# A change to a kernel

A Trainium2 kernel in raw Bass. Each change is traced through the code before it is run; then its result is given, and at the end why.

## The inputs

From the reference program:

~~~python
kernel_name = 'mk_recurrent_d1_jaxref_r8_1110f9'
~~~

The reference program's inputs, by name, type and shape:

~~~text
L0_attn_hidden_states: float32 [4, 512, 256]
L0_attn_qkv_w: float32 [3072, 256]
L0_attn_g_w: float32 [2048, 256]
L0_attn_b_w: float32 [16, 256]
L0_attn_gk_w: float32 [16, 256]
L0_attn_conv_w: float32 [3072, 4]
L0_attn_out_norm_w: float32 [128]
L0_attn_o_w: float32 [256, 2048]
L0_ffn_w1: float32 [704, 256]
L0_ffn_w2: float32 [704, 256]
L0_ffn_w3: float32 [256, 704]
~~~

## The kernel

This version passes the check below. Parts that the changes do not touch are left out, as marked.

~~~python
from contextlib import ExitStack
import concourse.bass as bass
from concourse import mybir
F32 = mybir.dt.float32
BF16 = mybir.dt.bfloat16
I32 = mybir.dt.int32
ALU = mybir.AluOpType
ACT = mybir.ActivationFunctionType
AX = mybir.AxisListType
P = 128
NB = 4
HG = 4
NC = 4
SEQ = NC * P
NG = 4
NI = NB * NG
D = 256
KD = D // P
F = 704
FM = 6
FR = F - (FM - 1) * P
# ... lines 22 to 25 left out
C_ID, C_STR, C_ONES = 0, 128, 256
C_ALL = 384
# ... lines 28 to 30 left out
C_DRAM = C_EYE + SEQ
AT = (0, 3, 1, 2)
STEPS = 31
class Count:
    def __init__(self, sem, per, step=1, start=0):
        self.sem, self.per, self.step, self.start = sem, per, step, start
    def after(self, n, k):
        return (n * self.per + k) * self.step + self.start
def wait(eng, count, n, k):
    v = count.after(n, k)
    if not isinstance(v, int) or v > count.start:
# ... lines 42 to 58 stand in the diff
FREED = {"P": ("raw", 6), "SK0": ("nk", 1), "GR0": ("gh", 1), "TV0": ("vn", 1), "TK0": ("kn", 1), "GT0": ("gr", 1),
         "E": ("e", 4), "OT": ("ot", 4), "OUT": ("acc", 4), "SQ0": ("nq", 1), "QK": ("pt", 4), "QR": ("eq", 3),
         "G": ("gate", 4)}
BANKS = 3
def parts_of(stage):
    name = stage.rstrip("0123456789")
    j = int(stage[len(name):] or 0)
    if name[0] in "LR":
        return name, j, -1 if name[0] == "R" and j == NC - 1 else 0
    return name, j, -1 if name in BACK else 1
def ring():
# ... lines 70 to 80 left out
def bodies(eng, name_, stages, before={}, after={}, last={}):
    def body(k, parity):
        for stage in ORDER[name_]:
# ... lines 84 to 87 left out
            if isinstance(n, int) and n == NI - 1 and shift == -1 and stage in last:
                last[stage]()
            if not (isinstance(n, int) and not 0 <= n < NI):
                stages[name](n, (parity + shift) % 2, j)
            elif n == NI and stage in after:
                after[stage]()
    for k in range(-1, NI + 1):
        body(k, k % 2)
RSQRT_STEPS = 3 + 3 * NEWTON
def rsqrt_steps(dve, sem, done, x, h, y, t):
    dve.wait_ge(sem, done)
    dve.tensor_scalar(h, x, -0.5, None, ALU.mult).then_inc(sem, 1)
    dve.tensor_scalar(y.bitcast(I32), x.bitcast(I32), 1, None, ALU.arith_shift_right).then_inc(sem, 1)
    dve.wait_ge(sem, done + 2)
    dve.tensor_scalar(y.bitcast(I32), y.bitcast(I32), -1.0, RSQRT_SEED, ALU.mult, ALU.add).then_inc(sem, 1)
    for i in range(NEWTON):
        dve.wait_ge(sem, done + 3 + 3 * i)
        dve.tensor_tensor(t, y, y, ALU.mult).then_inc(sem, 1)
        dve.wait_ge(sem, done + 4 + 3 * i)
        dve.tensor_tensor(t, t, h, ALU.mult).then_inc(sem, 1)
        dve.wait_ge(sem, done + 5 + 3 * i)
        dve.scalar_tensor_tensor(y, t, 1.5, y, ALU.add, ALU.mult).then_inc(sem, 1)
def attention_kernel(nc, x, wa, cw, bgk, wo, onw, w1t, w2t, w3t, cst, rows, diag, tri_d, out):
    ctx = ExitStack()
    with ctx:
        def sb(name, shape, dt=F32):
            return ctx.enter_context(nc.sbuf_tensor(name, shape, dt))
        def two(name, cols, dt=F32):
            return [sb(f"{name}{j}", [P, cols], dt) for j in range(2)]
        xnT = sb("xnT", [P, KD, NB * SEQ])
        acc = sb("acc", [P, NB * NC * D])
        cs = sb("cs", [P, C_ALL])
        cau = sb("cau", [P, P], BF16)
        idb = sb("idb", [P, P], BF16)
        one3 = sb("one3", [P, P], BF16)
        HX = sb("HX", [P, NC, P], BF16)
        GX = sb("GX", [P, NC, HG * P], BF16)
        eG, eGC, wK = sb("eG", [P, NI * 16]), sb("eGC", [P, NI * 16]), sb("wK", [P, NI * 16])
        wv = sb("wv", [P, 1])
        KT, Kn, Vn = two("KT", SEQ), two("Kn", SEQ), two("Vn", SEQ)
        QT, SG, BP, PT = two("QT", 4 * SEQ), two("SG", 4 * SEQ), two("BP", 4 * SEQ), two("PT", 4 * SEQ)
        rk, eq2, so = two("rk", NC), two("eq2", 16), two("so", 16)
        wk, sR, dec = two("wk", 16), two("sR", 16), two("dec", 16)
        T32, T64, U = sb("T32", [P, 2 * SEQ]), sb("T64", [P, 2 * SEQ]), two("U", 4 * SEQ)
        OB = sb("OB", [P, 4 * SEQ])
        wt = sb("wt", [P, 6, KD, P])
        wot = sb("wot", [P, HG, D])
        cwt = sb("cwt", [P, 6, 4])
        taps4 = sb("taps4", [P, 4 * SEQ])
        xr, cacc = ([taps4[:, (2 * a + j) * SEQ:(2 * a + j + 1) * SEQ] for j in range(2)] for a in range(2))
        th = two("th", SEQ)
        sqr = two("sqr", SEQ)
# ... lines 140 to 146 stand in the diff
        blkB, blkU, blkt = sb("blkB", [P, 32, 32]), sb("blkU", [P, 16, 32]), sb("blkt", [P, 144])
        newton = [sqr[0][:, 16 * j:16 * j + 16] for j in range(4)]
        kx, fx, fo = sb("kx", [P, NC]), sb("fx", [P, 16]), sb("fo", [P, 16])
        nhalf = sb("nhalf", [P, 16])
        banks = [ctx.enter_context(nc.psum_tensor(f"bank{j}", [P, 512], F32)) for j in range(8)]
        bX, bZ, bO, bY, bS = banks[3:8]
        def sem(name):
            return ctx.enter_context(nc.semaphore(name))
        def heads(t, c=None):
            a = t[:, :] if c is None else t[:, c * SEQ:(c + 1) * SEQ]
            return a.rearrange("p (h t) -> p h t", h=HG)
        def halves(t, c, odd, w):
            a = t[:, c * SEQ:(c + 1) * SEQ] if not isinstance(t, bass.AP) else t
            return a.rearrange("p (g a u) -> p g a u", a=2, u=w)[:, :, odd, :]
        def each(v, n=P):
            return v.unsqueeze(2).to_broadcast([P, v.shape[1], n])
        ident = cs[:, C_ID:C_ID + P]
        X = [QT[t // 8][:, (t % 8) * D:(t % 8 + 1) * D] for t in range(16)]
# ... lines 165 to 167 left out
        rowf = BP[0][:, 0:512]
        rest = BP[0][:, 512:1024]
        rowp = BP[1][:, 0:768].bitcast(BF16).rearrange("p (q a t) -> p q a t", q=4, a=3)
        c0 = PT[0][:, 0:C_END - C_ALL]
        bgs = BP[1][:, 1024:1088].rearrange("p (k o) -> p k o", k=KD)
        with nc.Block() as block:
# ... lines 174 to 179 left out
            def _(sp):
                xv = x.rearrange("(n t p) d -> n p t d", p=P, n=4)
                for j in range(4):
                    half = QT[j // 2][:, (j % 2) * 4 * D:(j % 2 + 1) * 4 * D]
                    sp.dma_start(half.rearrange("p (t d) -> p t d", d=D), xv[j]).then_inc(s_x[j], 16)
                sp.dma_start(cs[:, :], cst[:, 0:C_ALL]).then_inc(s_c, 16)
# ... lines 186 to 190 left out
            def _(pool):
                for t in (T32, X32, X64, HX, GX):
                    pool.memset(t[:], 0.0).then_inc(s_init, 1)
                pool.memset(acc[:, :], 0.0).then_inc(s_init, 1)
                pool.memset(T64[:, :], 0.0).then_inc(s_init, 1)
                for t in U:
# ... lines 197 to 200 left out
                for c in range(NC):
# ... lines 202 to 207 left out
            def _(dve):
# ... lines 209 to 217 left out
                tx, th_, ty, tt = (t[:, :] for t in newton)
                dve.tensor_scalar(tx, var, 1e-5, None, ALU.add).then_inc(s_ln, 1)
                rsqrt_steps(dve, s_ln, 33, tx, th_, ty, tt)
                for t in range(16):
                    if t == 0:
                        dve.wait_ge(s_ln, 33 + RSQRT_STEPS)
                    dve.tensor_scalar(X[t], X[t], mv[:, 2 * t:2 * t + 1], ty[:, t:t + 1],
                                      ALU.subtract, ALU.mult).then_inc(s_ln, 1)
# ... lines 226 to 230 left out
            def _(act):
                for q in range(0, 8, 2):
                    act.wait_ge(s_xt, q + 1)
                    act.copy(xnT[:, q // 4, (q % 4) * 512:(q % 4 + 1) * 512], banks[q][:, :]).then_inc(s_xte, 1)
            @block.tensor
            def _(pe):
                pe.wait_ge(s_c, 32)
                for q in range(8):
                    kk, tq = q // 4, q % 4
                    pe.wait_ge(s_ln, 33 + RSQRT_STEPS + 4 * tq + 4)
                    for j in range(4):
                        mm = pe.transpose(banks[q][:, j * P:(j + 1) * P], X[4 * tq + j][:, kk * P:(kk + 1) * P], ident)
                    mm.then_inc(s_xt, 1)
        FP = FM * P
        raw = [U[0][:, 0:KD * F], wt[:].rearrange("p t k o -> p (t k o)")[:, 0:KD * F]]
        w3 = [t[:, j * D:(j + 1) * D] for t in (KT[0], Kn[0], Vn[0]) for j in range(2)]
        w12 = [SG[0][:, j * KD * FP // 2:(j + 1) * KD * FP // 2].bitcast(BF16).rearrange("p (k f) -> p k f", k=KD) for j in range(2)]
        parts = [t[:, :].bitcast(BF16).rearrange("p (k t) -> p k t", k=KD) for t in (QT[0], BP[0], PT[0])]
        sums, thr, nthr = sqr[0][:, 0:6], sqr[0][:, 16:19], sqr[0][:, 32:35]
        hid = [t[:, j * SEQ:(j + 1) * SEQ] for t in (QT[1], PT[1]) for j in range(3)]
        f_w, f_sum, f_q, f_lo = (sem(x) for x in ("ffn_w_loaded", "abs_sums", "ternary_steps", "split_low"))
        f_up, f_th, f_hid, f_dn = (sem(x) for x in ("up_ready", "up_tanh", "hidden_ready", "down_ready"))
        def up(pe, b, m):
# ... lines 254 to 256 left out
            for w in range(2):
                for kk in range(KD):
                    for a in range(3):
                        mm = pe.matmul(banks[3 + 3 * w + m % 2][:, :], w12[w][:, kk, m * P:(m + 1) * P],
                                       parts[a][:, kk, bass.ds(b * SEQ, SEQ)],
                                       start=(kk == 0 and a == 0), stop=(kk == KD - 1 and a == 2))
            mm.then_inc(f_up, 1)
        def up_tanh(act, b, m):
            act.wait_ge(f_up, b * FM + m + 1)
            act.wait_ge(f_hid, b * FM + (m or 1))
            act.activation(th[m % 2][:, :], banks[3 + m % 2][:, :], ACT.Tanh, scale=0.5).then_inc(f_th, 1)
        def hidden(dve, b, m):
            dve.wait_ge(f_th, b * FM + m + 1)
            dve.wait_ge(f_dn, b * NC + 1)
            dve.scalar_tensor_tensor(hid[m], th[m % 2][:, :], 1.0, banks[6 + m % 2][:, :],
                                     ALU.add, ALU.mult).then_inc(f_hid, 1)
# ... lines 273 to 279 stand in the diff
        for name, per in dict(wkv=1, wq=1, wg=1, cl=1, wol=1, rowl=6, dgw=4, dgr=1, eye=1, tuw=1, ur=8).items():
            C[name] = Count(sem(name + "_dma"), per, 16)
        def bank(name):
            return banks[RING_AT[name] % BANKS]
        def wait_bank(pe, name, n):
            j, m = RING_AT[name] - BANKS, n
            while True:
                if j < 0:
                    j, m = j + len(RING), m - 1
                    if isinstance(m, int) and m < 0:
# ... lines 290 to 292 left out
                if here and isinstance(m, int):
                    here = 2 <= m < NI + 2 if use[3] else m < NI
# ... lines 295 to 298 left out
        def split(pool, q):
            b, kk = q // KD, q % KD
            def go():
                if q == 0:
                    wait(pool, C["o"], NI - 2, 4)
                    wait(pool, C["proj"], NI - 1, NT)
                r = xnT[:, kk, b * SEQ:(b + 1) * SEQ]
                for j in range(3):
                    part = parts[j][:, kk, b * SEQ:(b + 1) * SEQ]
                    if j:
                        pool.wait_ge(f_lo, 5 * q + 2 * j)
                    pool.tensor_copy(part, r).then_inc(f_lo, 1)
                    if j < 2:
                        pool.wait_ge(f_lo, 5 * q + 2 * j + 1)
                        pool.tensor_tensor(r, r, part, ALU.subtract).then_inc(f_lo, 1)
            return go
        with nc.Block() as block:
            @block.tensor
            def _(pe):
                def project(n, p, t):
# ... lines 319 to 322 left out
                    for kk in range(KD):
                        mm = pe.matmul(bank(name)[:, :], wt[:, t if t < 6 else t - 4, kk, :], xnT[:, kk, bass.ds((n // NG) * SEQ, SEQ)],
                                       start=(kk == 0), stop=(kk == KD - 1))
                    mm.then_inc(C["proj"].sem, 1)
                def gram(n, p, _):
                    wait(pe, C["silu"], n, 1)
                    wait_bank(pe, "GR0", n)
                    for c in range(NC):
                        kc = KT[p][:, c * P:(c + 1) * P]
                        mm = pe.matmul(bank("GR0")[:, c * P:(c + 1) * P], kc, kc, start=True, stop=True)
                    mm.then_inc(C["grp"].sem, 1)
                def gram_t(n, p, _):
                    wait(pe, C["gh"], n, 1)
                    wait_bank(pe, "GT0", n)
                    for c in range(NC):
                        mm = pe.transpose(bank("GT0")[:, c * P:(c + 1) * P], gsb[:, c * P:(c + 1) * P], ident)
                    mm.then_inc(C["gtp"].sem, 1)
                def rows_of(src, ready, k, name, done):
                    def go(n, p, _):
# ... lines 342 to 344 left out
                        for c in range(NC):
                            mm = pe.transpose(bank(name)[:, c * P:(c + 1) * P], t[:, c * P:(c + 1) * P], ident)
                        mm.then_inc(C[done].sem, 1)
                    return go
                def stats_k(n, p, _):
                    wait(pe, C["sq"], n, 1)
                    wait_bank(pe, "SK0", n)
                    for c in range(NC):
                        mm = pe.matmul(bank("SK0")[:, c:c + 1], sqr[1][:, c * P:(c + 1) * P], cs[:, C_ONES:C_ONES + 1],
                                       start=True, stop=True)
                    mm.then_inc(C["stat"].sem, 1)
                def stats_q(n, p, c):
                    wait(pe, C["sq"], n, 2 + c)
                    if c == 0:
                        wait_bank(pe, "SQ0", n)
                    for h in range(HG):
                        mm = pe.matmul(bank("SQ0")[:, 4 * c + h:4 * c + h + 1], sqr[c % 2][:, h * P:(h + 1) * P],
                                       cs[:, C_ONES:C_ONES + 1], start=True, stop=True)
                    mm.then_inc(C["sqp"].sem, 1)
# ... lines 364 to 377 left out
                def out_t(n, p, c):
                    wait(pe, C["fs"], n, c + 1)
                    wait_bank(pe, f"OT{c}", n + 2)
                    for h in range(HG):
                        o = c * SEQ + h * P
                        mm = pe.transpose(bank(f"OT{c}")[:, h * P:(h + 1) * P], OB[:, o:o + P], ident)
                    mm.then_inc(C["otp"].sem, 1)
                def out_proj(n, p, c):
                    wait(pe, C["ot"], n, c + 1)
                    wait(pe, C["wol"], n, 1)
                    wait_bank(pe, f"OUT{c}", n + 2)
                    for h in range(HG):
# ... lines 390 to 441 stand in the diff
                        mm = pe.matmul(bY[:, h * P:(h + 1) * P], heads(U[p], c)[:, h, :], rhs, start=True, stop=True)
                    mm.then_inc(C["y"].sem, 1)
                def rc(n, p, c):
                    wait(pe, C["ye"], n, c + 1)
                    wait(pe, C["pt"], n, c + 1)
                    if c:
                        wait(pe, C["qt"], n, c)
                    else:
                        wait(pe, C["oe"], n, 0)
                    for h in range(HG):
                        if c:
                            pe.matmul(bO[:, h * P:(h + 1) * P], heads(QT[p], c)[:, h, :], S[:, h * P:(h + 1) * P],
                                      start=True, stop=False)
                        mm = pe.matmul(bO[:, h * P:(h + 1) * P], heads(PT[p], c)[:, h, :], RY[:, h * P:(h + 1) * P],
                                       start=(c == 0), stop=True)
                    mm.then_inc(C["o"].sem, 1)
                def rd(n, p, c):
# ... lines 459 to 462 left out
                    for h in range(HG):
                        mm = pe.matmul(bS[:, h * P:(h + 1) * P], Kh[c % 2][:, h * P:(h + 1) * P], RY[:, h * P:(h + 1) * P],
                                       start=True, stop=True)
                    mm.then_inc(C["su"].sem, 1)
                def scalars():
                    for t in range(16):
                        for kk in range(KD):
                            mm = pe.matmul(bX[:, 32 * t:32 * t + 32], xnT[:, kk, t * P:(t + 1) * P], bgs[:, kk, :],
                                           start=(kk == 0), stop=(kk == KD - 1))
                    mm.then_inc(s_z, 1)
                def cumsums():
                    pe.wait_ge(s_g, 8)
                    pe.matmul(bZ[:, 0:256], c0[:, C_TRI - C_ALL:C_TRI - C_ALL + P], gl, start=True, stop=True)
                    pe.matmul(bZ[:, 256:512], cs[:, C_ONES:C_ONES + P], gl, start=True, stop=True).then_inc(s_cum, 1)
                def transpose_rows():
                    pe.wait_ge(s_g, 10)
                    for q, src in enumerate((Gs, Gs, Hs, Hs)):
                        mm = pe.transpose(bO[:, q * P:(q + 1) * P], src[:, (q % 2) * P:(q % 2 + 1) * P], ident)
                    mm.then_inc(s_rt, 1)
                def first_ups(*ms):
                    if ms[0] == 0:
                        pe.wait_ge(f_q, 6)
# ... lines 485 to 488 left out
                bodies(pe, "pe", dict(
                    P=project, G=lambda n, p, t: project(n, p, t + 6), GR=gram, GT=gram_t,
                    TK=rows_of(KT, "silu", 1, "TK0", "tkp"), TV=rows_of(VT, "silu", 2, "TV0", "tvp"),
                    SK=stats_k, SQ=stats_q, E=exponent, QR=row_g, QK=qk, OT=out_t, OUT=out_proj,
                    Lc=lc, Ld=ld, Le=le, Lf=lf, Ra=ra, Rb=rb, Rc=rc, Rd=rd),
                       before=dict(P0=scalars, P2=cumsums, SK=transpose_rows),
                       last=dict(OT0=lambda: first_ups(0, 1, 2), OT1=lambda: first_ups(3), OUT0=lambda: first_ups(4),
                                 OUT1=lambda: first_ups(5)))
            @block.scalar
            def _(act):
                def conv_start(n, p, t):
# ... lines 500 to 503 left out
                    act.copy(xr[t % 2][:, :], bank(f"P{t}")[:, :])
                    act.activation(cacc[t % 2][:, :], bank(f"P{t}")[:, :], ACT.Identity,
                                   scale=cwt[:, t, 3:4]).then_inc(C["raw"].sem, 1)
                def silu_tanh(n, p, t):
                    wait(act, C["conv"], n, 3 * t + 3)
                    wait(act, C["silu"], n, t - 1)
                    if t < 2:
                        wait(act, C["gate"], n - 1, HG)
                    act.activation(th[t % 2][:, :], cacc[t % 2][:, :], ACT.Tanh, scale=0.5).then_inc(C["th"].sem, 1)
                def gate_tanh(n, p, h):
# ... lines 514 to 516 left out
                    else:
                        wait(act, C["gate"], n, h - 1)
                    act.activation(th[h % 2][:, :], bank(f"G{h}")[:, :], ACT.Tanh, scale=0.5).then_inc(C["th"].sem, 1)
                def gram_scaled(n, p, _):
# ... lines 521 to 523 left out
                    for c in range(NC):
# ... lines 525 to 527 left out
                def k_rows(n, p, _):
                    wait(act, C["tkp"], n, 1)
                    wait(act, C["kh"], n - 2, 3)
                    act.copy(Kn[p][:, :], bank("TK0")[:, :]).then_inc(C["kn"].sem, 1)
                def v_rows(n, p, _):
                    wait(act, C["tvp"], n, 1)
                    wait(act, C["rr"], n - 2, 3)
                    act.mul(Vn[p][:, :], bank("TV0")[:, :], 0.5).then_inc(C["vn"].sem, 1)
                def decay(n, p, c):
                    wait(act, C["ep"], n, c + 1)
                    wait(act, C["o"], n - 2, c + 1)
                    act.activation(PT[p][:, c * SEQ:(c + 1) * SEQ], bank(f"E{c}")[:, :], ACT.Exp).then_inc(C["e"].sem, 1)
                def row_decay(n, p, c):
                    wait(act, C["qrp"], n, c)
                    wait(act, C["bp"], n, 4)
                    wait(act, C["qt"], n, c - 1)
# ... lines 544 to 560 stand in the diff
                    act.copy(RY[:, :], bY[:, :]).then_inc(C["ye"].sem, 1)
                def rc(n, p, c):
                    wait(act, C["o"], n, c + 1)
                    wait(act, C["otp"], n - 1, c + 1)
                    act.copy(OB[:, c * SEQ:(c + 1) * SEQ], bO[:, :]).then_inc(C["oe"].sem, 1)
                def square_k(n, p, _):
                    wait(act, C["silu"], n, 1)
                    wait(act, C["sqp"], n - 1, 4)
                    act.activation(sqr[1][:, :], KT[p][:, :], ACT.Square).then_inc(C["sq"].sem, 1)
                def square_q(n, p, c):
                    wait(act, C["silu"], n, 6)
# ... lines 572 to 591 left out
                def decays():
                    act.wait_ge(s_cum, 1)
                    act.activation(eG[:, :], bZ[:, 0:256], ACT.Exp).then_inc(s_eg, 1)
                    act.activation(eGC[:, :], bZ[:, 256:512], ACT.Exp).then_inc(s_eg, 1)
# ... lines 596 to 598 left out
                    act.mul(eG[:, :], eG[:, :], -1.0).then_inc(s_eg, 1)
                def first_tanhs(*ms):
                    if ms[0] == 0:
                        wait(act, C["gate"], NI - 1, HG)
                    for m in ms:
                        up_tanh(act, 0, m)
                bodies(act, "act", dict(
                    P=conv_start, H=silu_tanh, G=gate_tanh, GS=gram_scaled, TK=k_rows, TV=v_rows, E=decay,
                    SK=square_k, SQ=square_q, QR=row_decay, Lc=lc, Le=le, Lf=lf, Rb=rb, Rc=rc, Ro=square_o, FS=scale_out),
                       before=dict(P0=softplus, H0=decays),
                       last=dict(FS0=lambda: first_tanhs(0, 1), FS2=lambda: first_tanhs(2), FS3=lambda: first_tanhs(3)))
                first_tanhs(4, 5)
            @block.vector
            def _(dve):
                def tap(d):
                    def conv(n, p, t):
# ... lines 615 to 619 left out
                        dve.scalar_tensor_tensor(a[:, d:SEQ], b[:, 0:SEQ - d], cwt[:, t, 3 - d:4 - d], a[:, d:SEQ],
                                                 ALU.mult, ALU.add).then_inc(C["conv"].sem, 1)
                    return conv
                def silu(n, p, t):
# ... lines 624 to 630 left out
                    else:
                        wait(dve, C["o"], n - 2, 4)
                        dst = QT[p][:, :].rearrange("p (c h t) -> p c h t", c=NC, h=HG)[:, :, t - 2, :]
                    a, b = th[t % 2][:, :], cacc[t % 2][:, :]
                    if t >= 2:
                        a, b = (v.rearrange("p (c t) -> p c t", c=NC) for v in (a, b))
                    dve.scalar_tensor_tensor(dst, a, 1.0, b, ALU.add, ALU.mult).then_inc(C["silu"].sem, 1)
                def gate(n, p, h):
                    wait(dve, C["th"], n, 7 + h)
                    wait(dve, C["ot"], n - 2, 4)
                    dve.scalar_tensor_tensor(SG[p][:, h * SEQ:(h + 1) * SEQ], th[h % 2][:, :], 1.0, bank(f"G{h}")[:, :],
                                             ALU.add, ALU.mult).then_inc(C["gate"].sem, 1)
                def stats_k(n, p, _):
                    wait(dve, C["stat"], n, 1)
                    dve.tensor_scalar(kx[:, :], bank("SK0")[:, 0:NC], 4e-6, None, ALU.add).then_inc(C["nk"].sem, 1)
                def gram_cols(n, p, _):
# ... lines 647 to 649 left out
                    for c in range(NC):
                        last = dve.scalar_tensor_tensor(gr[:, c * P:(c + 1) * P], bank("GT0")[:, c * P:(c + 1) * P],
                                                        rk[p][:, c:c + 1], cs[:, C_STR:C_STR + P], ALU.mult, ALU.mult)
                    last.then_inc(C["gr"].sem, 1)
                def stats_q(n, p, _):
                    wait(dve, C["sqp"], n, 4)
                    dve.tensor_scalar(eq2[p][:, :], bank("SQ0")[:, 0:16], OUT_EPS * P, OUT_EPS * P * 4e-6,
                                      ALU.mult, ALU.add).then_inc(C["nq"].sem, 1)
                def weigh(n, p, c):
                    wait(dve, C["qkp"], n, c + 1)
                    wait(dve, C["bp"], n, c + 1)
                    t = PT[p][:, c * SEQ:(c + 1) * SEQ]
                    dve.scalar_tensor_tensor(t, bank(f"QK{c}")[:, :], rk[p][:, c:c + 1], t,
                                             ALU.mult, ALU.mult).then_inc(C["pt"].sem, 1)
# ... lines 664 to 670 stand in the diff
                    g = blocks(gr[:, c * P:(c + 1) * P].unsqueeze(1).to_broadcast([P, HG, P]))
                    dve.tensor_tensor(b[:, :, 0:4:3, :], pt[:, :, 0:2, :], g[:, :, 0:2, :], ALU.mult)
# ... lines 673 to 700 stand in the diff
                        j = 4 * c + h
                        last = dve.scalar_tensor_tensor(RY[:, h * P:(h + 1) * P], bO[:, h * P:(h + 1) * P], sR[p][:, j:j + 1],
                                                        Vn[p][:, c * P:(c + 1) * P], ALU.mult, ALU.add)
                    last.then_inc(C["rr"].sem, 1)
                    if isinstance(n, int) and n == NI - 1 and c == NC - 1:
                        ternary(1)()
                def rd(n, p, c):
                    wait(dve, C["su"], n, c + 1)
                    wait(dve, C["o"], n, c + 1)
                    if c == 0:
                        dve.tensor_copy(S[:, :], bS[:, :]).then_inc(C["s"].sem, 1)
                    else:
                        wait(dve, C["s"], n, c)
                        for h in range(HG):
                            j = 4 * c + h
                            s = S[:, h * P:(h + 1) * P]
                            last = dve.scalar_tensor_tensor(s, s, dec[p][:, j:j + 1], bS[:, h * P:(h + 1) * P],
                                                            ALU.mult, ALU.add)
                        last.then_inc(C["s"].sem, 1)
                def rs(n, p, c):
                    wait(dve, C["o2"], n, c + 1)
                    dve.tensor_reduce(so[p][:, 4 * c:4 * c + 4], heads(o2), AX.X, ALU.add).then_inc(C["sr"].sem, 1)
                def out_factor(n, p, _):
# ... lines 724 to 726 left out
                    dve.scalar_tensor_tensor(fx[:, :], so[p][:, :], 1.0 / P, eq2[p][:, :], ALU.mult, ALU.add).then_inc(C["fx"].sem, 1)
                def gated(n, p, c):
# ... lines 729 to 731 left out
                    dve.scalar_tensor_tensor(heads(OT[c % 2]), bank(f"OT{c}")[:, :].rearrange("p (h t) -> p h t", h=HG),
                                             wv[:, 0:1], sg, ALU.mult, ALU.mult).then_inc(C["ot"].sem, 1)
                def add_out(n, p, c):
                    wait(dve, C["outp"], n, c + 1)
                    a = acc[:, bass.ds((n // NG) * (NC * D) + c * D, D)]
                    dve.tensor_tensor(a, bank(f"OUT{c}")[:, 0:D], a, ALU.add).then_inc(C["acc"].sem, 1)
                def log_sigmoids():
                    dve.wait_ge(s_z, 1)
                    dve.tensor_copy(zs, bX[:, :]).then_inc(s_zc, 1)
                    dve.wait_ge(s_zc, 1)
                    dve.tensor_scalar(na, zs, -1.0, None, ALU.mult).then_inc(s_zc, 1)
# ... lines 743 to 747 left out
                    sv = spl.rearrange("p (b c o) -> p b c o", b=NB, c=NC)
                    for b in range(NB):
                        for dst, o, f in ((gl, 0, 1.0 / 16.0), (lb, 16, 1.0)):
                            dve.tensor_scalar(dst[:, b * 64:(b + 1) * 64].rearrange("p (g c h) -> p g c h", g=NG, c=NC),
                                              sv[:, b, :, o:o + 16].rearrange("p c (g h) -> p g c h", g=NG),
                                              f, None, ALU.mult).then_inc(s_g, 1)
                def decays():
                    dve.wait_ge(s_eg, 2)
                    dve.wait_ge(s_g, 8)
                    dve.tensor_copy(Gs, bZ[:, 0:256]).then_inc(s_g, 1)
                    dve.tensor_tensor(Hs, lb, bZ[:, 0:256], ALU.subtract).then_inc(s_g, 1)
                    dve.wait_ge(s_g, 10)
                    dve.tensor_tensor(Ws, Hs, bZ[:, 256:512], ALU.add).then_inc(s_w, 1)
                    dve.wait_ge(s_bg, 32)
                    dve.tensor_scalar(wv[:, :], wv[:, :], 0.5, None, ALU.mult).then_inc(s_w, 1)
# ... lines 763 to 776 left out
                def abs_sums(*js):
                    def go():
                        if js[0] == 0:
                            dve.memset(sums, 0.0).then_inc(f_sum, 1)
                            dve.wait_ge(f_w, 16 * (2 + FM))
                            dve.wait_ge(f_sum, 1)
                        for j in js:
                            src = raw[j] if j < 2 else (KT[0], Kn[0])[j - 2][:, :] if j < 4 else w3[4]
                            dve.tensor_reduce(sums[:, j:j + 1], src, AX.X, ALU.add, apply_absolute_value=True).then_inc(f_sum, 1)
                        if js[-1] == 4:
                            dve.tensor_reduce(sums[0:FR, 5:6], w3[5][0:FR], AX.X, ALU.add, apply_absolute_value=True).then_inc(f_sum, 1)
                    return go
                def ternary(j):
                    def go():
                        if j < 2:
                            todo = [(w12[j][:, :, 0:F], raw[j].rearrange("p (k f) -> p k f", k=KD),
                                     taps4[:, 0:KD * F].rearrange("p (k f) -> p k f", k=KD), P)]
                        else:
                            todo = [(t[0:r, 0:w], t[0:r, 0:w], taps4[0:r, i * SEQ:i * SEQ + w], r) for i, (t, r, w) in enumerate(
                                ((KT[0], P, SEQ), (Kn[0], P, SEQ), (Vn[0], P, D)))]
                            todo.append((w3[5][0:FR], w3[5][0:FR], taps4[0:FR, 3 * SEQ:3 * SEQ + D], FR))
                            dve.memset(w3[5][FR:P], 0.0).then_inc(f_q, 1)
                        done = 2 + 2 * j + (j == 2)
                        dve.wait_ge(f_q, done)
                        for i, (dst, src, low, r) in enumerate(todo):
                            dve.tensor_scalar(low, src, nthr[0:r, j:j + 1], None, ALU.is_lt).then_inc(f_q, 1)
                            dve.wait_ge(f_q, done + 1 + 2 * i)
                            dve.scalar_tensor_tensor(dst, src, thr[0:r, j:j + 1], low, ALU.is_gt, ALU.subtract).then_inc(f_q, 1)
                    return go
                def pads():
                    for w in w12:
                        dve.memset(w[:, :, F:FP], 0.0)
                ffn = dict(H2=abs_sums(0), H3=abs_sums(1), H4=abs_sums(2, 3), H5=abs_sums(4), QK2=pads, QK3=ternary(0))
# ... lines 810 to 815 left out
                bodies(dve, "dve", dict(
                    Ca=tap(1), Cb=tap(2), Cc=tap(3), H=silu, G=gate, SK=stats_k, GT=gram_cols, SQ=stats_q, QK=weigh,
                    BB=build_b, Lt=lt, Ld=ld, Ra=ra, Rd=rd, Rs=rs, FN=out_factor, OT=gated, OUT=add_out),
                       before=dict(Ca0=log_sigmoids, Cc0=decays, Ca1=row_splits), after=ffn,
                       last=dict(OT0=lambda: first_hiddens(0, 1), OT1=lambda: first_hiddens(2), OUT0=lambda: first_hiddens(3)))
                first_hiddens(4, 5)
            @block.gpsimd
            def _(pool):
                def q_decay(n, p, c):
# ... lines 825 to 828 left out
                    pool.tensor_tensor(q, q, gr[:, :], ALU.mult).then_inc(C["qt"].sem, 1)
                def invert_blocks(n, p, j):
                    sub = C["sub"]
# ... lines 832 to 834 left out
                    for s in range(*((0, 11), (11, 21), (21, STEPS))[j]):
                        r, w = s // 2 + 1, STEPS - s
# ... lines 837 to 839 left out
                        wait(pool, sub, n, 2 * s)
                        pool.tensor_tensor(t, col, row, ALU.mult).then_inc(sub.sem, 1)
                        wait(pool, sub, n, 2 * s + 1)
                        u = blkU[:, 0:r, s + 1:32]
                        pool.tensor_tensor(u, u, t, ALU.subtract).then_inc(sub.sem, 1)
                def norm_k(n, p, _):
# ... lines 846 to 848 left out
                    pool.tensor_tensor(rk[p][:, :], kx[:, :], nhalf[:, 0:NC], ALU.pow).then_inc(C["kn_"].sem, 1)
                    r, g = each(rk[p][:, :], HG), bass.ds(n * 16, 16)
                    def by(t):
                        return t.rearrange("p (c h) -> p c h", c=NC)
                    wait(pool, C["kn_"], n, 1)
                    pool.tensor_tensor(by(wk[p][:, :]), by(wK[:, g]), r, ALU.mult).then_inc(C["ks_"].sem, 1)
                    pool.tensor_tensor(by(sR[p][:, :]), by(eG[:, g]), r, ALU.mult).then_inc(C["ks_"].sem, 1)
# ... lines 856 to 860 left out
                def k_scaled(n, p, c):
# ... lines 862 to 865 left out
                    pool.tensor_tensor(heads(Kh[c % 2]), k, each(wk[p][:, 4 * c:4 * c + 4]), ALU.mult).then_inc(C["kh"].sem, 1)
                split_at = ("IV0", "IV1", "IV2", "QR1")
                bodies(pool, "pool", dict(QR=q_decay, IV=invert_blocks, SK=norm_k, FN=norm_o, Rk=k_scaled),
                       after={stage: split(pool, q) for q, stage in enumerate(split_at)})
            @block.sync
            def _(sp):
                def weights(n, name, lo, hi):
                    wait(sp, C["proj"], n - 1, 2 if lo == 0 else NT)
                    sp.dma_start(wt[:, lo:hi], wa[bass.ds(n % NG, 1), :, lo:hi].rearrange("a p t k o -> (a p) t k o")
# ... lines 875 to 882 left out
                def row_parts(n):
                    wait(sp, C["ep"], n - 1, 4)
                    wait(sp, C["qrp"], n - 1, 3)
                    i = n % NI
# ... lines 887 to 894 left out
                def blocks_out(n, p):
                    wait(sp, C["bp"], n, 4)
                    for b in range(4):
                        src = BP[p][32 * b:32 * b + 32, :].rearrange("p (u t) -> p u t", t=P)[:, :, 32 * AT[b]:32 * AT[b] + 32]
                        dst = diag.rearrange("(b u) r t -> b r u t", b=4)[b]
                        sp.dma_start(dst, src).then_inc(C["dgw"].sem, 16)
                    wait(sp, C["sub"], n - 1, 2 * STEPS)
# ... lines 902 to 905 left out
                def store_inverses(n):
                    wait(sp, C["sub"], n, 2 * STEPS)
# ... lines 908 to 910 left out
                def place_inverses(n, p):
                    wait(sp, C["y"], n - 2, 4)
                    wait(sp, C["tt"], n - 2, 4)
                    for b in range(4):
                        for q in range(2):
                            dst = U[p][32 * b + q:32 * b + 32:2, :].rearrange("p (u t) -> p u t", t=P)[:, :, 32 * b:32 * b + 32]
# ... lines 917 to 943 left out
                for n in range(1, NI - 1):
                    body(n, n % 2)
                    out_weights(n)
                for name, m in (("wkv", 1), ("wq", 1), ("cl", 1), ("rowl", 6)):
                    wait(sp, C[name], NI, m)
                wait(sp, C["o"], NI - 2, 4)
                wait(sp, C["y"], NI - 2, 4)
                wait(sp, C["tt"], NI - 2, 4)
                wait(sp, C["kh"], NI - 2, 3)
                wait(sp, C["proj"], NI - 1, NT)
# ... lines 954 to 958 left out
                out_weights(NI - 1)
        xin, fin = (VT[:, 0:D], VT[:, D:2 * D]), (gr[:, 0:D], gr[:, D:2 * D])
        tg = [Kh[j][:, 0:D] for j in range(2)]
        ug = [OT[j][:, 0:D] for j in range(2)]
        with nc.Block() as block:
            f_tg, f_ug, f_xin, f_fin, f_st = (sem(x) for x in ("down_tanh", "gated_steps", "x_reloaded", "final_ready", "stored"))
            @block.sync
            def _(sp):
                sp.sem_inc(f_st, 16)
                with sp.Fori(0, NB) as b:
                    for c in range(NC):
                        t = b * NC + c
# ... lines 971 to 974 left out
                sp.wait_ge(f_st, 16 * NB * NC + 16)
            @block.gpsimd
            def _(pool):
                for q in range(4, KD * NB):
                    split(pool, q)()
            @block.vector
            def _(dve):
                for x1 in (f_ug, f_fin):
                    dve.sem_inc(x1, 1)
                def gated(b):
                    for c in range(NC):
                        t = b * NC + c
                        dve.wait_ge(f_tg, t + 1)
                        dve.scalar_tensor_tensor(ug[c % 2], tg[c % 2], 1.0, banks[c % 2][:, 0:D], ALU.add, ALU.mult).then_inc(f_ug, 1)
                        dve.wait_ge(f_ug, 2 * t + 2)
                        dve.scalar_tensor_tensor(ug[c % 2], ug[c % 2], 0.25, acc[:, bass.ds(t * D, D)], ALU.mult, ALU.mult).then_inc(f_ug, 1)
# ... lines 991 to 993 left out
                        dve.tensor_tensor(fin[c % 2], ug[c % 2], xin[c % 2], ALU.add).then_inc(f_fin, 1)
# ... lines 995 to 1000 left out
            def _(act):
                def down_tanh(b):
                    for c in range(NC):
                        t = b * NC + c
                        act.wait_ge(f_dn, t + 2)
                        act.wait_ge(f_ug, 2 * t - 1 if c > 0 else 2 * t + 1)
                        act.activation(tg[c % 2], banks[c % 2][:, 0:D], ACT.Tanh, scale=0.25).then_inc(f_tg, 1)
# ... lines 1008 to 1013 left out
            def _(pe):
                def down(b):
                    for c in range(NC):
                        t = b * NC + c
                        pe.wait_ge(f_ug, 2 * t + 1 if c == 0 else 2 * t - 1)
                        for m in range(FM):
                            if c == 0:
                                pe.wait_ge(f_hid, b * FM + m + 2)
                            mm = pe.matmul(banks[c % 2][:, 0:D], hid[m][:, c * P:(c + 1) * P], w3[m],
                                           start=(m == 0), stop=(m == FM - 1))
                        mm.then_inc(f_dn, 1)
# ... lines 1025 to 1029 left out
def constants():
# ... lines 1031 to 1040 left out
    c[:, C_ONES:C_ONES + P] = 1.0
# ... lines 1042 to 1044 left out
def kernel(**inputs):
# ... lines 1046 to 1050 left out
    qkv = a["attn_qkv_w"].reshape(6 * HG, P, D)
    tap = a["attn_conv_w"].reshape(6 * HG, P, 4)
    gw = a["attn_g_w"].reshape(4 * HG, P, D)
    order = [[16 + g, 20 + g] + [4 * g + h for h in range(HG)] for g in range(NG)]
    tiles = np.stack([np.concatenate([qkv[order[g]], gw[4 * g:4 * g + 4]]) for g in range(NG)])
    arrays = {
        "x": a["attn_hidden_states"].reshape(NI * P, D),
# ... lines 1058 to 1060 left out
        "wo": a["attn_o_w"].reshape(D, NG, HG, P).transpose(1, 3, 2, 0),
# ... lines 1062 to 1067 left out
    args = {k[3:]: nc.dram_tensor(k, v.shape, mb.dt.from_np(v.dtype), kind="ExternalInput").ap() for k, v in arrays.items()}
# ... lines 1069 to 1071 left out
    out = nc.dram_tensor("out", (NI * P, D), F32, kind="ExternalOutput").ap()
    attention_kernel(nc, out=out, **args)
    r = run_bass_kernel_spmd(nc, [arrays], core_ids=[0])
    return r.results[0]["out"].reshape(NB, SEQ, D)
~~~

## The check

Each version is built for the chip and then run in the instruction-level simulator with its race detector on. The run must end, and the outputs must be finite and agree with the reference within bounds. A version can fail by a data race, a semaphore race, a deadlock, NaN or inf, wrong values, a read of memory that it has not written, or a refusal by the build. The simulator fills memory that was never written with NaN and refuses most reads of bytes that still belong to an earlier tile.

## Change 1, to the kernel above

~~~diff
--- before.py
+++ after.py
@@ -42,17 +42,17 @@
         eng.wait_ge(count.sem, v)
 ORDER = dict(
     pe="""
-        P0 Ra3 P1 Rb3 Rc3 P2 SK TV GR E0 TK E1 E2 Lc0 P3 Ld0 GT E3 Le0 P4 OT0 Lf0 P5 Lc1 OT1 Rb0 Ld1 OUT0
-        Rc0 Le1 OUT1 Rd0 Lf1 OT2 OT3 Ra1 Lc2 OUT2 Rb1 Ld2 OUT3 Rc1 Le2 Rd1 G0 Lf2 G1 Lc3
-        Ra2 SQ0 SQ1 Ld3 Rb2 SQ2 SQ3 QR1 QK0 QK1 Le3 QK2 Rc2 QK3 QR2 Lf3 G2 QR3 Rd2 G3""".split(),
+        P0 Ra3 P1 Rb3 Rc3 P2 SK TV GR E0 TK E1 E2 Lc0 P3 GT Ld0 E3 P4 Le0 OT0 P5 Lf0 OT1 Lc1 OUT0 Rb0 OUT1 Ld1
+        Rc0 OT2 Le1 Rd0 OT3 Ra1 OUT2 Lf1 Rb1 OUT3 Rc1 G0 Rd1 G1
+        Ra2 SQ0 SQ1 Rb2 SQ2 SQ3 QR1 QK0 QK1 QK2 Rc2 QK3 QR2 G2 QR3 Rd2 G3""".split(),
     act="""
-        P0 P1 Rb3 H0 H1 Rc3 SK Ro3 P2 TV E0 GS TK E1 E2 H2 Lc0 P3 FS0 FS1 E3 Le0 P4 Lf0 H3 FS2 P5 Lc1 FS3
-        Rb0 H4 Rc0 Le1 Ro0 H5 Lf1 Lc2 Rb1 Rc1 Le2 Ro1 G0 Lf2 SQ0 SQ1 G1 Lc3 SQ2 SQ3 Rb2 QR1 Le3 Rc2 Ro2 QR2
-        Lf3 QR3 G2 G3""".split(),
+        P0 P1 Rb3 H0 H1 Rc3 SK Ro3 P2 TV E0 GS TK E1 E2 H2 Lc0 P3 FS0 FS1 E3 P4 Le0 H3 FS2 P5 Lf0 FS3 Lc1
+        Rb0 H4 Rc0 Le1 Ro0 H5 Lf1 Rb1 Rc1 Ro1 G0 SQ0 SQ1 G1 SQ2 SQ3 Rb2 QR1 Rc2 Ro2 QR2
+        QR3 G2 G3""".split(),
     dve="""
-        Ra3 Ca0 Cb0 Cc0 Ca1 Cb1 Cc1 H0 H1 SK Ca2 Cb2 Cc2 Rs3 FN Lt H2 GT BB0 BB1 BB2 Ld0 BB3 Ca3 Cb3 Cc3 OT0 H3 OT1 Ld1
-        OUT0 OUT1 Rd0 Ca4 Cb4 Cc4 OT2 OT3 Ra1 Rs0 Ca5 Cb5 Cc5 H4 OUT2 Ld2 OUT3 Rd1 H5 Rs1 G0 G1
-        Ra2 SQ3 Ld3 QK0 QK1 QK2 QK3 G2 Rd2 Rs2 G3""".split(),
+        Ra3 Ca0 Cb0 Cc0 Ca1 Cb1 Cc1 H0 H1 SK Ca2 Cb2 Cc2 Rs3 FN Lt H2 GT BB0 BB1 Ld0 BB2 BB3 Ca3 Cb3 Cc3 OT0 H3 OT1
+        OUT0 OUT1 Ld1 Rd0 Ca4 Cb4 Cc4 OT2 OT3 Ra1 Rs0 Ca5 Cb5 Cc5 H4 OUT2 OUT3 Rd1 H5 Rs1 G0 G1
+        Ra2 SQ3 QK0 QK1 QK2 QK3 G2 Rd2 Rs2 G3""".split(),
     pool="""
         SK Rk0 Rk1 FN Rk2 IV0 IV1 IV2 QR1 QR2 QR3""".split())
 BACK = ("FN", "FS", "OT", "OUT")
@@ -140,7 +140,7 @@
         VT = sb("VT", [P, SEQ])
         gr = sb("gr", [P, SEQ])
         gsb = VT
-        X32, X64 = sb("X32", [P, HG * 64]), sb("X64", [P, HG * 64])
+        X32, X64 = sb("X32", [P, SEQ]), sb("X64", [P, SEQ])
         RY = sb("RY", [P, SEQ])
         S, o2 = sb("S", [P, SEQ]), sb("o2", [P, SEQ])
         Kh, OT = two("Kh", SEQ), two("OT", SEQ)
@@ -273,7 +273,7 @@
         C = {name: Count(sem(name), per) for name, per in dict(
             proj=NT, raw=6, conv=18, th=6 + HG, silu=6, sq=5, stat=1, sqp=4, nk=1, kn_=1, ks_=3, nq=1,
             tkp=1, kn=1, tvp=1, vn=1, grp=1, gh=1, gtp=1, gr=1, ep=4, e=4, bp=4, qkp=4, pt=4, qrp=3, eq=3, qt=3,
-            gate=4, sub=2 * STEPS, tt=4, x32=4, xe32=4, z32=4, u64=4, x64=4, xe64=4, z64=4, uf=4,
+            gate=4, sub=2 * STEPS, tt=4, x32=2, xe32=2, z32=2, u64=2, x64=2, xe64=2, z64=2, uf=2,
             ks=3, rr=3, y=4, ye=4, o=4, oe=4, su=3, s=3, kh=3, o2=4, sr=4, fx=1, nf=1, fs=4, otp=4, ot=4,
             outp=4, acc=4).items()}
         C["outp"].start = 1
@@ -390,52 +390,53 @@
                         mm = pe.matmul(bank(f"OUT{c}")[:, 0:D], OT[c % 2][:, h * P:(h + 1) * P], wot[:, h, :],
                                        start=(h == 0), stop=(h == HG - 1))
                     mm.then_inc(C["outp"].sem, 1)
-                def half(t, c, odd, w):
-                    a = halves(t, c or 0, odd, w)
-                    n = a.shape[1] // HG
-                    return [a[:, h * n:(h + 1) * n, :] for h in range(HG)]
-                def unit(t, c, h):
-                    return t[:, 256 * c + 64 * h:256 * c + 64 * h + 64]
+                def unit(t, u, w, lo, hi):
+                    return t[:, u * w + lo:u * w + hi]
+                def odd_blocks(t, u):
+                    return t[:, u * P:u * P + P].rearrange("p (m a t) -> p m a t", m=2, a=2)[:, :, 1, :]
                 def lc(n, p, c):
                     wait(pe, C["tt"], n, 2)
                     wait(pe, C["xe64"], n, c)
-                    for h in range(HG):
-                        mm = pe.matmul(bX[0:64, 64 * h:64 * h + 64], heads(BP[p], c)[:, h, 64:128], unit(T32, c, h), start=True, stop=True)
+                    for j in range(8):
+                        mm = pe.matmul(unit(bX, j, 64, 0, 64)[0:64], unit(BP[p], 8 * c + j, P, 64, P), unit(T32, 8 * c + j, 64, 0, 64),
+                                       start=True, stop=True)
                     mm.then_inc(C["x32"].sem, 1)
                 def ld(n, p, c):
                     wait(pe, C["xe32"], n, c + 1)
                     wait(pe, C["uf"], n, c)
-                    if n == NI - 1 and c == NC - 1:
-                        pe.wait_ge(f_sum, 7)
-                        ones = cs[:, C_ONES:C_ONES + P]
-                        pe.matmul(bZ[:, 256:258], ones, sums[:, 0:2], start=True, stop=True)
-                        for j in range(2, 6):
-                            pe.matmul(bZ[:, 258:259], ones, sums[:, j:j + 1], start=(j == 2), stop=(j == 5))
-                    for h in range(HG):
-                        mm = pe.matmul(bZ[0:64, 64 * h:64 * h + 64], X32[:, 64 * h:64 * h + 64], half(U[p], c, 1, 32)[h], start=True, stop=True)
+                    for j in range(8):
+                        mm = pe.matmul(unit(bZ, j, 64, 0, 64)[0:64], unit(X32, j, 64, 0, 64), odd_blocks(U[p], 8 * c + j), start=True, stop=True)
                     mm.then_inc(C["z32"].sem, 1)
                 def le(n, p, c):
                     wait(pe, C["u64"], n, c + 1)
                     wait(pe, C["tt"], n, 4)
-                    for h in range(HG):
-                        mm = pe.matmul(bX[64:128, 64 * h:64 * h + 64], heads(BP[p], c)[:, h, 32:96], unit(T64, c, h), start=True, stop=True)
+                    for j in range(8):
+                        mm = pe.matmul(unit(bX, j, 64, 0, 64)[64:P], unit(BP[p], 8 * c + j, P, 32, 96), unit(T64, 8 * c + j, 64, 0, 64),
+                                       start=True, stop=True)
                     mm.then_inc(C["x64"].sem, 1)
                 def lf(n, p, c):
                     wait(pe, C["xe64"], n, c + 1)
-                    for h in range(HG):
-                        mm = pe.matmul(bZ[0:64, 64 * h:64 * h + 64], X64[:, 64 * h:64 * h + 64], heads(U[p], c)[:, h, 64:128],
+                    for j in range(8):
+                        mm = pe.matmul(unit(bZ, j, 64, 0, 64)[0:64], unit(X64, j, 64, 0, 64), unit(U[p], 8 * c + j, P, 64, P),
                                        start=True, stop=True)
                     mm.then_inc(C["z64"].sem, 1)
                 def ra(n, p, c):
                     wait(pe, C["s"], n, c)
                     wait(pe, C["oe"], n, c)
+                    if n == NI - 1 and c == 2:
+                        wait(pe, C["uf"], n, 2)
+                        pe.wait_ge(f_sum, 7)
+                        ones = cs[:, C_ONES:C_ONES + P]
+                        pe.matmul(bZ[:, 0:2], ones, sums[:, 0:2], start=True, stop=True)
+                        for j in range(2, 6):
+                            pe.matmul(bZ[:, 2:3], ones, sums[:, j:j + 1], start=(j == 2), stop=(j == 5))
                     pe.matmul(bO[:, :], KT[p][:, c * P:(c + 1) * P], S[:, :], start=True, stop=True).then_inc(C["ks"].sem, 1)
                 def rb(n, p, c):
                     if c:
                         wait(pe, C["rr"], n, c)
                     else:
                         wait(pe, C["vn"], n, 1)
-                    wait(pe, C["uf"], n, c + 1)
+                    wait(pe, C["uf"], n, c // 2 + 1)
                     wait(pe, C["ye"], n, c)
                     for h in range(HG):
                         rhs = RY[:, h * P:(h + 1) * P] if c else Vn[p][:, 0:P]
@@ -544,17 +545,16 @@
                     act.activation(gr[:, :], bank(f"QR{c}")[:, :], ACT.Exp).then_inc(C["eq"].sem, 1)
                 def lc(n, p, c):
                     wait(act, C["x32"], n, c + 1)
-                    x = bX[0:64, 0:256].rearrange("p (h m u) -> p h m u", h=HG, m=2)
-                    y = X32[:, :].rearrange("p (h m u) -> p h m u", h=HG, m=2)
+                    x, y = (t.rearrange("p (j m u) -> p j m u", j=8, m=2) for t in (bX[0:64, :], X32[:, :]))
                     act.mul(y[32:64, :, 0, :], x[32:64, :, 0, :], -1.0)
                     act.mul(y[96:128, :, 1, :], x[0:32, :, 1, :], -1.0).then_inc(C["xe32"].sem, 1)
                 def le(n, p, c):
                     wait(act, C["x64"], n, c + 1)
-                    act.mul(X64[64:128, :], bX[64:128, 0:256], -1.0).then_inc(C["xe64"].sem, 1)
+                    act.mul(X64[64:128, :], bX[64:128, :], -1.0).then_inc(C["xe64"].sem, 1)
                 def lf(n, p, c):
                     wait(act, C["z64"], n, c + 1)
-                    act.copy(heads(U[p], c)[0:64, :, 64:128],
-                             bZ[0:64, 0:256].rearrange("p (h u) -> p h u", h=HG)).then_inc(C["uf"].sem, 1)
+                    u = U[p][:, 8 * c * P:8 * (c + 1) * P].rearrange("p (j t) -> p j t", j=8)
+                    act.copy(u[0:64, :, 64:128], bZ[0:64, :].rearrange("p (j u) -> p j u", j=8)).then_inc(C["uf"].sem, 1)
                 def rb(n, p, c):
                     wait(act, C["y"], n, c + 1)
                     wait(act, C["o"], n, c)
@@ -664,7 +664,7 @@
                 def build_b(n, p, c):
                     wait(dve, C["e"], n, c + 1)
                     wait(dve, C["gr"], n, 1)
-                    wait(dve, C["x64"], n - 2, 4)
+                    wait(dve, C["x64"], n - 2, 2)
                     def blocks(t):
                         return t.rearrange("p h (b t) -> p h b t", b=4)
                     b, pt = blocks(heads(BP[p], c)), blocks(heads(PT[p], c))
@@ -673,28 +673,28 @@
                     dve.tensor_tensor(b[:, :, 1:3, :], pt[:, :, 2:4, :], g[:, :, 2:4, :], ALU.mult).then_inc(C["bp"].sem, 1)
                 def lt(n, p, _):
                     wait(dve, C["ur"], n, 8)
-                    wait(dve, C["x32"], n - 1, 4)
+                    wait(dve, C["x32"], n - 1, 2)
                     u = U[p][:, :].rearrange("p (u t) -> p u t", t=P)
                     t32, t64 = (t[:, :].rearrange("p (u t) -> p u t", t=64) for t in (T32, T64))
                     dve.transpose(t32[0:32, :, 0:32], u[0:32, :, 0:32]).then_inc(C["tt"].sem, 1)
                     dve.transpose(t32[64:96, :, 32:64], u[64:96, :, 64:96]).then_inc(C["tt"].sem, 1)
-                    wait(dve, C["x64"], n - 1, 4)
+                    wait(dve, C["x64"], n - 1, 2)
                     dve.transpose(t64[0:32, :, 0:32], u[0:32, :, 0:32]).then_inc(C["tt"].sem, 1)
                     dve.transpose(t64[32:64, :, 32:64], u[32:64, :, 32:64]).then_inc(C["tt"].sem, 1)
                 def ld(n, p, c):
                     wait(dve, C["z32"], n, c + 1)
-                    if n == NI - 1 and c == NC - 1:
-                        dve.tensor_scalar(thr, bZ[:, 256:259], 0.5 / (F * D), 0.5e-8, ALU.mult, ALU.add).then_inc(f_q, 1)
-                        dve.tensor_scalar(nthr, bZ[:, 256:259], -0.5 / (F * D), -0.5e-8, ALU.mult, ALU.add).then_inc(f_q, 1)
-                    u = heads(U[p], c)
-                    z = bZ[0:64, 0:256].rearrange("p (h m u) -> p h m u", h=HG, m=2)
-                    t64 = T64[:, 256 * c:256 * c + 256].rearrange("p (h t) -> p h t", h=HG)
+                    u = U[p][:, 8 * c * P:8 * (c + 1) * P].rearrange("p (j t) -> p j t", j=8)
+                    z = bZ[0:64, :].rearrange("p (j m u) -> p j m u", j=8, m=2)
+                    t64 = T64[:, SEQ * c:SEQ * (c + 1)].rearrange("p (j t) -> p j t", j=8)
                     dve.tensor_copy(u[0:32, :, 32:64], z[0:32, :, 0, :])
                     dve.transpose(t64[32:64, :, 0:32], z[0:32, :, 0, :])
                     dve.tensor_copy(u[64:96, :, 96:128], z[32:64, :, 1, :]).then_inc(C["u64"].sem, 1)
                 def ra(n, p, c):
                     wait(dve, C["ks"], n, c)
                     wait(dve, C["o"], n, c)
+                    if n == NI - 1 and c == 2:
+                        dve.tensor_scalar(thr, bZ[:, 0:3], 0.5 / (F * D), 0.5e-8, ALU.mult, ALU.add).then_inc(f_q, 1)
+                        dve.tensor_scalar(nthr, bZ[:, 0:3], -0.5 / (F * D), -0.5e-8, ALU.mult, ALU.add).then_inc(f_q, 1)
                     wait(dve, C["vn"], n, 1)
                     wait(dve, C["ks_"], n, 3)
                     for h in range(HG):
~~~

### Trace

1. The hunks, in order.
   - ORDER: PE, ACT and DVE drop Lc2/3, Ld2/3, Le2/3, Lf2/3; the rest are moved.
   - X32 and X64 grow from [128,256] to [128,512].
   - Eight counts (x32, xe32, z32, u64, x64, xe64, z64, uf) go from 4 to 2 per n.
   - PE lc/ld/le/lf run eight units on bX and bZ. The threshold sums move from ld (bZ 256:259) to ra c=2 (bZ 0:3). rb waits for uf `c // 2 + 1`.
   - ACT lc/le/lf take 512 columns.
   - DVE build_b and lt wait for 2, ld takes eight units, and thr/nthr move into ra.

2. Bank ring. Its builder is partly left out, but BANKS is 3 and the names come from the PE order. Both versions, with L and R removed, read: P0 P1 P2 SK TV GR E0 TK E1 E2 P3 GT E3 P4 OT0 P5 OT1 OUT0 OUT1 OT2 OT3 OUT2 OUT3 G0 G1 SQ0 SQ1 SQ2 SQ3 QR1 QK0 QK1 QK2 QK3 QR2 G2 QR3 G3. The ring sequence is unchanged, so each bank keeps its place.

3. Space. In bytes per partition: xnT and acc 32768; cs 1536; cau/idb/one3 768; HX/GX 5120; eG/eGC/wK/wv 3076; KT/Kn/Vn 12288; QT/SG/BP/PT 65536; small pairs 672; T32/T64 8192; U 16384; OB 8192; wt 6144; wot 4096; cwt 96; taps4 8192; th/sqr 8192; VT/gr 4096; X32/X64 4096; RY/S/o2 6144; Kh/OT 8192; blk tiles 6720; kx/fx/fo/nhalf 208. The sum is 210708. The Trainium skill's SBUF page gives about 208 KiB usable, 212992. About 2284 bytes remain, less padding. It fits, narrowly.

4. Indexing. T32 is 1024 wide, 16 units of 64; `8 * c + j` covers 0..15 for c=0,1. The old unit `256 * c + 64 * h` is 64*(4c+h), the same numbering. BP unit u starts at 128u; old head h of c began at 512c+128h, the same. Last trip c=1, j=7: BP columns 1984:2048, T32 960:1024, bX 448:512. All are in bounds and each output lies in one 2 KiB bank.

5. Shapes. `odd_blocks` gives [128,2,32], 64 columns, blocks 32:64 and 96:128 of the unit, as old `halves` with w=32 did. Output is [64,64]. ACT lc views bX[0:64] and X32 as (8,2,32); lf copies [64,8,64] to [64,8,64]. DVE ld: `SEQ * c` is 512c = 64*8c, and its transpose is [32,8,32] on both sides. Every start partition is 0, 32, 64 or 96. Closed.

6. Unwritten bytes? X32 and X64 are cleared by `pool.memset(t[:], 0.0)` over the full tile, so the new columns are zero in the rows never rewritten. U and T32/T64 keep their sizes and the printed memsets of T32 and T64; the U loop's body is left out and unchanged.

7. Is BP for units 0..7 ready at Lc0 when only tt 2 is awaited? build_b for n runs a body before L. `blocks_out` waits bp n 4 before the DMA chain that ends in ur, and `lt` waits ur 8. So tt implies all four BP chunks. Closed.

8. bX. Lc0 writes partitions 0:64; ACT reads and raises xe32; Ld0, DVE ld, u64 follow; Le0 waits `C["u64"], n, c + 1` and writes 64:128; ACT reads and raises xe64; Lc1 waits xe64 1. At n+1, Lc0 waits xe64 2(n+1). No two engines meet in the bank.

9. bZ. Ld0 writes, DVE reads to u64, Le0 and xe64 1 follow, Lf0 writes, ACT reads to uf 1, Ld1 waits uf 1. Startup cumsums used all 512 columns of bZ; DVE decays read them before its Lt in DVE order, and ACT decays precede ACT Lc0. Ld0 sits behind tt and xe32, so those reads are over.

10. Write after read. ACT Lc1 overwrites X32 after x32 2, raised by PE Lc1, which follows Ld0; the TensorE page says matmuls complete in program order. X64 likewise: x64 2 follows Lf0. DVE Ld1 writes T64 512:1024 while Le0 reads 0:512: disjoint. T32 and T64 reuse waits x32 and x64 n-1, 2, the full new count; BP reuse waits x64 n-2, 2.

11. U. Rb0 and Rb1 read units 0..7 and wait uf 1; Rb2 and Rb3 read 8..15 and wait uf 2. ACT Lf1 writes only units 8..15, so it may overlap Rb0/Rb1. `place_inverses` waits y n-2 4, past Rb3 and hence past uf 2.

12. Deadlock? A middle body by hand:
   - PE Lc0 needs tt 2 from DVE Lt, GT needs ACT GS, and Ld0 needs ACT Lc0. DVE GT, BB0, BB1, Ld0 need e 2 and z32 1, all available. PE E3 then feeds ACT E3, which feeds BB3.
   - ACT Le0 needs PE Le0, which needs u64 1; DVE Ld0 precedes BB2. ACT H3 needs Cc3, with act P3 earlier.
   - PE Lf0, OT1, Lc1 need xe64 1, fs 2 and P4's bank; ACT Lf0, FS3, Lc1 follow in step.
   - PE OUT1 needs DVE OT1, which needs DVE H3, which needs ACT H3: earlier.
   - PE Ld1 needs xe32 2; DVE Ld1 follows OUT1, both produced earlier on PE.
   - PE Le1 precedes Rd0 and needs u64 2; DVE has Ld1 before Rd0. ACT H4 needs Cc4 after DVE Rd0; PE Rd0 does not need H4.
   - ACT Rc0 and Le1 then run; PE Ra1 gets oe 1. DVE Rs0 needs ACT Ro0, after Le1, whose matmul is issued.
   - ACT H5 needs Cc5; Lf1 needs PE Lf1 after OUT2, which needs ot 3, from DVE OT2 before Ra1.
   - PE Rb1 needs rr 1; OUT3 needs ot 4; Rd1 follows G0, whose bank OT3 is freed. No cycle is found.

13. Threshold sums at n=15. PE Ra2 waits uf 2 (ACT Lf1, earlier in ACT order) and f_sum 7. f_sum is memset 1, j=0..4 five, row part one: 7, complete at DVE H5, before DVE Ra2. The weight load behind f_w waits on n=14 work and proj; lines 954-958 are left out. H2 already waited there before PE Ra2 on the printed path, so the DVE gate is not new.

14. Is bZ 0:3 safe? uf 2 means Lf1's read is done. The group in column 2 runs j=2..5 without another start between; `ks` is raised by the later bO matmul, which completes after these. DVE waits `C["ks"], n, c` with c=2, the second of three ks increments, the one Ra2 raises. Then thr and nthr bring f_q to 2. Ra2 precedes QK3, so `ternary(0)` finds its 2. first_ups overwrites bX and bZ only at f_q 6 = 2+2+2, past both reads.

15. thr sits in sqr[0] 16:19 and nthr in 32:35. The last PE reader of these columns is SQ2 for n=15, one body earlier; the ks wait orders it. The f_q increments come from one engine in one order, so no semaphore race.

16. Weighing. Counts, waits and last-iteration hooks agree with two groups of eight. The riskiest new access is the sum matmul into bZ 0:3, closed by `wait(pe, C["uf"], n, 2)` and by the ks increment behind it. The remaining doubts are the narrow space margin and omitted lines that might use an old count. The forecast is a pass.

Verdict before the run: it passes the check (chance of passing: 88 in 100).

### Result

The version passed the check. It also gave the right result on a Trainium2 chip.

## Why change 1 passed

A near version deadlocked:

~~~text
DeadlockException: Deadlock detected!
simulate(): machine quiescent with 46 timeline(s) still parked — deadlock:
  core 0 I-11832: parked on SemWait { wait: SyncWait { sync_type: semaphore, id: 163, ant_name: Some("z32"), wait_mode: sem_ge_imm, wait_value: Some(32), wait_reg: None }, receive_overhead_ns: 7 }
  core 0 I-14532: parked on SemWait { wait: SyncWait { sync_type: semaphore, id: 175, ant_name: Some("su"), wait_mode: sem_ge_imm, wait_value: Some(46), wait_reg: None }, receive_overhead_ns: 35 }
[cut]
~~~

From that version to this one:

~~~diff
--- before.py
+++ after.py
@@ -405,10 +405,4 @@
                     wait(pe, C["xe32"], n, c + 1)
                     wait(pe, C["uf"], n, c)
-                    if n == NI - 1 and c == 1:
-                        pe.wait_ge(f_sum, 7)
-                        ones = cs[:, C_ONES:C_ONES + P]
-                        pe.matmul(bX[:, 0:2], ones, sums[:, 0:2], start=True, stop=True)
-                        for j in range(2, 6):
-                            pe.matmul(bX[:, 2:3], ones, sums[:, j:j + 1], start=(j == 2), stop=(j == 5))
                     for j in range(8):
                         mm = pe.matmul(unit(bZ, j, 64, 0, 64)[0:64], unit(X32, j, 64, 0, 64), odd_blocks(U[p], 8 * c + j), start=True, stop=True)
@@ -430,4 +424,11 @@
                     wait(pe, C["s"], n, c)
                     wait(pe, C["oe"], n, c)
+                    if n == NI - 1 and c == 2:
+                        wait(pe, C["uf"], n, 2)
+                        pe.wait_ge(f_sum, 7)
+                        ones = cs[:, C_ONES:C_ONES + P]
+                        pe.matmul(bZ[:, 0:2], ones, sums[:, 0:2], start=True, stop=True)
+                        for j in range(2, 6):
+                            pe.matmul(bZ[:, 2:3], ones, sums[:, j:j + 1], start=(j == 2), stop=(j == 5))
                     pe.matmul(bO[:, :], KT[p][:, c * P:(c + 1) * P], S[:, :], start=True, stop=True).then_inc(C["ks"].sem, 1)
                 def rb(n, p, c):
@@ -683,7 +684,4 @@
                 def ld(n, p, c):
                     wait(dve, C["z32"], n, c + 1)
-                    if n == NI - 1 and c == 1:
-                        dve.tensor_scalar(thr, bX[:, 0:3], 0.5 / (F * D), 0.5e-8, ALU.mult, ALU.add).then_inc(f_q, 1)
-                        dve.tensor_scalar(nthr, bX[:, 0:3], -0.5 / (F * D), -0.5e-8, ALU.mult, ALU.add).then_inc(f_q, 1)
                     u = U[p][:, 8 * c * P:8 * (c + 1) * P].rearrange("p (j t) -> p j t", j=8)
                     z = bZ[0:64, :].rearrange("p (j m u) -> p j m u", j=8, m=2)
@@ -695,4 +693,7 @@
                     wait(dve, C["ks"], n, c)
                     wait(dve, C["o"], n, c)
+                    if n == NI - 1 and c == 2:
+                        dve.tensor_scalar(thr, bZ[:, 0:3], 0.5 / (F * D), 0.5e-8, ALU.mult, ALU.add).then_inc(f_q, 1)
+                        dve.tensor_scalar(nthr, bZ[:, 0:3], -0.5 / (F * D), -0.5e-8, ALU.mult, ALU.add).then_inc(f_q, 1)
                     wait(dve, C["vn"], n, 1)
                     wait(dve, C["ks_"], n, 3)
~~~

The easiest place to break is the last iteration's threshold sums. They need `f_sum` 7: one memset, five reductions for j=0..4, and the row part. The last two come from `H5=abs_sums(4)`. H has shift +1, so its `after` hook at n == NI runs in body 15, the body of Ld1 and Ra2 for n=15.

The near version put `pe.wait_ge(f_sum, 7)` in PE ld at `c == 1`, before the matmuls that raise `z32`. DVE order has Ld1 before H5, and DVE ld starts with `wait(dve, C["z32"], n, c + 1)`, which is 15*2+2 = 32. PE waited for H5 and DVE for z32. The message prints z32 with `wait_value: Some(32)`. The su wait for 46 = 15*3+1 is likely downstream: PE never reaches Rd0. Its waiter is not named.

In this version the wait sits in PE ra at c == 2. DVE runs `H5 Rs1 G0 G1 Ra2`, and PE has already issued Ld1, so H5 needs nothing behind the wait. `wait(pe, C["uf"], n, 2)` keeps bZ 0:3 off Lf1's read, and DVE's `ks` wait (15*3+2 = 47) orders its read after the sums. The deciding rule comes from the code: in-order queues must not wait on work behind each other's waits. The message confirms it.

The trace in hindsight. The forecast was right. Step 13 decided it: `f_sum` 7 is "complete at DVE H5, before DVE Ra2", the exact order the near version lacked at Ld1. Step 14 adds the bZ guard and the second of three ks increments; both recount. The space sum of 210708 bytes, 2284 below 212992, recounts too. The pass settles the doubt about space and the one about omitted lines that might use an old count. Steps 2, 6 and 13 touched left-out lines: the ring builder, the U memsets and the last weight load. The chip run also gave the right result.

To carry over. When stages are merged and a last-iteration hook must move, check that every increment its wait needs comes, in the producer engine's own order, before that engine's next wait on work issued behind the hook.
